# Macaron block: routed-expert feed-forward layers around a selective state-space scan

A Trainium2 kernel in raw Bass, and a series of changes to it. Each change is traced through the code, then its result is given.

The kernel normalises token rows, routes each token to one expert, adds a shared expert, runs a selective state-space scan over each sequence, and then repeats the expert layer. Each engine runs its own program, and counting semaphores are the only order between them. In the expert phase the sync queue loads sorted token tiles and stores results, the tensor engine transposes and multiplies into PSUM banks `H`, `T` and `Y`, the scalar engine applies tanh and copies, and the vector engine forms the hidden values and copies `Y` into four slots of `y_sb`. In the scan phase the tensor engine spreads one row of B and C per step into `PB` and `PC`, the vector engine forms `dbx` and scans it, gpsimd multiplies by C, and the tensor engine accumulates into `YA`. The scan buffers `da`, `dbx`, `hs`, `gs` and `c_sb` have two slots chosen by step parity; `PB` and `PC` are one bank each.

## The inputs

The reference program's inputs, by name, type and shape:

~~~text
L0_attn_x: float32 [4, 512, 256]
L0_attn_W_x: float32 [96, 256]
L0_attn_W_dt: float32 [256, 64]
L0_attn_b_dt: float32 [256]
L0_attn_A_log: float32 [256, 16]
L0_attn_D: float32 [256]
L0_ffn_router_w: float32 [256, 8]
L0_ffn_gate_w: float32 [8, 256, 256]
L0_ffn_up_w: float32 [8, 256, 256]
L0_ffn_down_w: float32 [8, 256, 256]
L0_ffn_shared_gate_w: float32 [256, 256]
L0_ffn_shared_up_w: float32 [256, 256]
L0_ffn_shared_down_w: float32 [256, 256]
~~~

## The kernel

This version passes the check below.

~~~python
from contextlib import ExitStack
import concourse.bass as bass
from concourse import mybir
ALU = mybir.AluOpType
ACT = mybir.ActivationFunctionType
AX = mybir.AxisListType
F32 = mybir.dt.float32
BF16 = mybir.dt.bfloat16
I32 = mybir.dt.int32
U32 = mybir.dt.uint32
P = 128
LN_EPS = 1e-5
def macaron_kernel(nc, x, w_xT, w_dtT, b_dt, a_log, d_skip, router_w, gate_w, up_w, down_w,
                   sh_gate_w, sh_up_w, sh_down_w, out):
    BATCH, L, D = x.shape
    E, _, F = gate_w.shape
    R = w_dtT.shape[0]
    N = a_log.shape[1]
    KC = D // P
    LT = L // P
    GROUPS = 2
    GB = BATCH // GROUPS
    GT = GB * LT
    GTOK = GT * P
    NR = GT + E - 1
    TS = NR + 2
    SHARED = E
    assert D == F == KC * P and L == 512 and GT == 8 and E == 8 and NR == 15 and N == 16
    x_rows = x.rearrange("b l d -> (b l) d").rearrange("(t p) d -> p t d", p=P)
    out_rows = out.rearrange("b l d -> (b l) d").rearrange("(t p) d -> p t d", p=P)
    sorted_rows = [nc.dram_tensor(f"sorted_rows{g}", [NR * P, D], F32, kind="Internal").ap() for g in range(GROUPS)]
    expert_out = [nc.dram_tensor(f"expert_out{g}", [NR * P, D], F32, kind="Internal").ap() for g in range(GROUPS)]
    with ExitStack() as ctx:
        def sb(name, shape, dt=F32):
            return ctx.enter_context(nc.sbuf_tensor(name, shape, dt))
        def sem(name):
            return ctx.enter_context(nc.semaphore(name))
        x_sb = sb("x_sb", [P, BATCH * LT, D])
        xn = [sb(f"xn{g}", [P, GT, D]) for g in range(GROUPS)]
        xnT = [sb(f"xnT{g}", [P, KC, GTOK]) for g in range(GROUPS)]
        w_gu = sb("w_gu", [P, KC, E + 1, 2 * F])
        w_dn = sb("w_dn", [P, KC, E + 1, D])
        w_rt = sb("w_rt", [P, KC, E])
        w_x = sb("w_x", [P, KC, R + 3 * 2 * N])
        w_dt = sb("w_dt", [R, D])
        b_sb = sb("b_sb", [P, KC])
        d_sb = sb("d_sb", [P, KC])
        a_in = sb("a_in", [P, KC, N])
        a_exp = sb("a_exp", [P, KC, N])
        a_neg = sb("a_neg", [P, KC, N])
        dt_sb = [sb(f"dt{g}", [P, KC, GTOK]) for g in range(GROUPS)]
        dtx = [sb(f"dtx{g}", [P, KC, GTOK]) for g in range(GROUPS)]
        bc_parts = [sb(f"bc_parts{g}", [96, GTOK], BF16) for g in range(GROUPS)]
        ident = sb("ident", [P, P])
        before = sb("before", [P, P], BF16)
        ones = sb("ones", [P, P], BF16)
        pick = sb("pick", [96, 2 * N], BF16)
        zero_row = sb("zero_row", [P, D])
        zeros = zero_row[:]
        neg_half = sb("neg_half", [P, GT])
        e_less = sb("e_less", [P, E])
        tile_no = sb("tile_no", [P, NR])
        tile_first = sb("tile_first", [P, GT])
        keep = sb("keep", [P, E, GT])
        stats = sb("stats", [P, GT, 6])
        mv = sb("mv", [P, GT, 2])
        var_eps = sb("var_eps", [P, GT])
        rstd = sb("rstd", [P, GT])
        top = sb("top", [P, GT])
        is_top = sb("is_top", [P, GT, E])
        cand = sb("cand", [P, GT, E])
        first = sb("first", [P, GT])
        onehot = sb("onehot", [P, E, GT], BF16)
        score = sb("score", [P, 3, GT])
        upto = sb("upto", [P, E, GT])
        over = sb("over", [P, E, GT])
        n_tiles = sb("n_tiles", [P, E])
        tiles_upto = sb("tiles_upto", [P, E])
        ones_e = sb("ones_e", [P, E])
        start_e = sb("start_e", [P, 2, E])
        slot_m = sb("slot_m", [P, 4, E, GT])
        slot_f = sb("slot_f", [P, GT])
        slot = [sb(f"slot{g}", [P, GT], U32) for g in range(GROUPS)]
        past = sb("past", [P, NR, E])
        expert_f = sb("expert_f", [P, NR])
        expert = [sb(f"expert{g}", [P, NR], I32) for g in range(GROUPS)]
        xg = sb("xg", [P, 4, D])
        tt = sb("tt", [P, 2, 4, P])
        th = sb("th", [P, 2, F])
        q_sb = sb("q_sb", [P, 2, F])
        h_sb = sb("h_sb", [P, 2, F])
        y_sb = sb("y_sb", [P, 4, D])
        da = sb("da", [P, 2, KC, L])
        dbx = sb("dbx", [P, 2, KC, L])
        hs = sb("hs", [P, 2, KC, L])
        gs = sb("gs", [P, 2, KC, L])
        c_sb = sb("c_sb", [P, 2, L])
        sh_th = hs[:, 0]
        sh_q = hs[:, 1]
        sh_h = gs
        rank_sb = c_sb[0:R, 0, :]
        split_r = da[:, 0, 0, :]
        sp_abs, sp_exp, sp_w, sp_ln = dbx[:, 0], dbx[:, 1], hs[:, 0], hs[:, 1]
        sp_max, sp_tmp = gs[:, 0], gs[:, 1]
        mid_part = c_sb[:, 1, :].bitcast(BF16)[:, 0:L]
        bank = [ctx.enter_context(nc.psum_tensor(f"bank{i}", [P, 512], F32)) for i in range(8)]
        H = bank[0:2]
        T, Y = bank[2], bank[3]
        PB, PC = bank[4], bank[5]
        YA = bank[6:8]
        LG = H[0][:, 0:GT * E].rearrange("p (i e) -> p i e", e=E)
        RANK = Y[:, 0:E * GT].rearrange("p (e i) -> p e i", e=E)
        COUNT = Y[:, E * GT:2 * E * GT].rearrange("p (e i) -> p e i", e=E)
        x_in = [sem(f"x_in{g}") for g in range(GROUPS)]
        small_in = sem("small_in")
        router_in = sem("router_in")
        shared_in = sem("shared_in")
        experts_in = sem("experts_in")
        zeros_set = sem("zeros_set")
        zeros_out = sem("zeros_out")
        consts = sem("consts")
        pool_chain = sem("pool_chain")
        dve_chain = sem("dve_chain")
        ln_stats, ln_rstd, ln_xn, ln_tp, ln_xnT = (sem(f"ln_{s}") for s in ("stats", "rstd", "xn", "tp", "xnT"))
        rt_logits, rt_top, rt_exp, rt_onehot, rt_count, rt_read, rt_slot, rt_expert, rt_scaled, rt_scattered = (
            sem(f"rt_{s}") for s in ("logits", "top", "exp", "onehot", "count", "read", "slot", "expert", "scaled",
                                     "scattered"))
        sh_gu, sh_tanh, sh_mul, sh_hidden, sh_y, sh_x = (
            sem(f"sh_{s}") for s in ("gu", "tanh", "mul", "hidden", "y", "x"))
        ff_gu, ff_tanh, ff_mul, ff_hidden, ff_tp, ff_tpc, ff_y, ff_yc = (
            sem(f"ff_{s}") for s in ("gu", "tanh", "mul", "hidden", "tp", "tpc", "y", "yc"))
        ff_in = [sem(f"ff_in{u}") for u in range(4)]
        ff_out = [sem(f"ff_out{u}") for u in range(4)]
        back_in = [sem(f"back_in{i}") for i in range(GT)]
        back_x = sem("back_x")
        a_ready = sem("a_ready")
        pj_bc, pj_hi, pj_split, pj_rank, pj_rankc, pj_z, pj_abs, pj_exp, pj_w, pj_ln, pj_max, pj_dt, pj_dtx, pj_xd = (
            sem(f"pj_{s}") for s in ("bc", "hi", "split", "rank", "rankc", "z", "abs", "exp", "w", "ln", "max",
                                     "dt", "dtx", "xd"))
        sc_b, sc_c, sc_cc, sc_da, sc_dbx, sc_h, sc_g, sc_tp, sc_x = (
            sem(f"sc_{s}") for s in ("b", "c", "cc", "da", "dbx", "h", "g", "tp", "x"))
        done = sem("done")
        block = ctx.enter_context(nc.Block())
        def uses(u):
            return len(range(u, NR, 4))
        @block.sync
        def _(sp):
            for g in range(GROUPS):
                sp.dma_start(x_sb[:, g * GT:(g + 1) * GT, :], x_rows[:, g * GT:(g + 1) * GT, :]).then_inc(x_in[g], 16)
                if g == 0:
                    sp.dma_start(w_rt[:], router_w.rearrange("(k p) e -> p k e", p=P)).then_inc(router_in, 16)
                    sp.dma_start(w_gu[:, :, SHARED, 0:F], sh_gate_w.rearrange("(k p) f -> p k f", p=P)).then_inc(shared_in, 16)
                    sp.dma_start(w_gu[:, :, SHARED, F:], sh_up_w.rearrange("(k p) f -> p k f", p=P)).then_inc(shared_in, 16)
                    sp.dma_start(w_dn[:, :, SHARED, :], sh_down_w.rearrange("(k p) f -> p k f", p=P)).then_inc(shared_in, 16)
            sp.wait_ge(zeros_set, 1)
            for g in range(GROUPS):
                sp.dma_start(sorted_rows[g].rearrange("(j p) d -> p j d", p=P),
                             zeros.unsqueeze(1).to_broadcast([P, NR, D])).then_inc(zeros_out, 16)
            for k in range(KC):
                for w, lo in ((gate_w, 0), (up_w, F)):
                    sp.dma_start(w_gu[:, k, 0:E, lo:lo + F],
                                 w[:, k * P:(k + 1) * P, :].rearrange("e p f -> p e f")).then_inc(experts_in, 16)
                sp.dma_start(w_dn[:, k, 0:E, :],
                             down_w[:, k * P:(k + 1) * P, :].rearrange("e p f -> p e f")).then_inc(experts_in, 16)
            sp.dma_start(w_x[:, :, 0:R], w_xT[:, 0:R].rearrange("(k p) r -> p k r", p=P)).then_inc(small_in, 16)
            for c in range(3):
                sp.dma_start(w_x[:, :, R + c * 2 * N:R + (c + 1) * 2 * N],
                             w_xT[:, R:].rearrange("(k p) r -> p k r", p=P)).then_inc(small_in, 16)
            sp.dma_start(w_dt[:], w_dtT).then_inc(small_in, 16)
            sp.dma_start(b_sb[:], b_dt).then_inc(small_in, 16)
            sp.dma_start(d_sb[:], d_skip).then_inc(small_in, 16)
            sp.dma_start(a_in[:], a_log.rearrange("(k p) n -> p k n", p=P)).then_inc(small_in, 16)
            def load(r, j0, i4=0):
                u = j0 % 4
                if j0 >= 4:
                    sp.wait_ge(ff_tp, TS * r + j0 - 3 + i4)
                elif r > 0:
                    sp.wait_ge(ff_tp, TS * r)
                sp.dma_start(xg[:, u, :], sorted_rows[r % 2][bass.ds((j0 + i4) * P, P), :]).then_inc(ff_in[u], 16)
            def store(r, j0, i4=0):
                sp.wait_ge(ff_yc, NR * r + j0 + 1 + i4)
                sp.dma_start(expert_out[r % 2][bass.ds((j0 + i4) * P, P), :], y_sb[:, j0 % 4, :]).then_inc(ff_out[j0 % 4], 16)
            for r in range(2 * GROUPS):
                sp.wait_ge(rt_scattered, 16 * GT * (r + 1))
                for j in range(4):
                    load(r, j)
                for j in (4, 5):
                    load(r, j)
                with nc.Fori(0, 5, 4, engines=[nc.sync.engine]) as i4:
                    for u in range(4):
                        load(r, 6 + u, i4)
                        store(r, u, i4)
                load(r, 14)
                for j in range(8, NR):
                    store(r, j)
                if r >= GROUPS:
                    g = r - GROUPS
                    sp.wait_ge(back_x, GT * (r + 1))
                    sp.dma_start(out_rows[:, g * GT:(g + 1) * GT, :], x_sb[:, g * GT:(g + 1) * GT, :]).then_inc(done, 16)
            sp.wait_ge(done, 16 * GROUPS)
        @block.gpsimd
        def _(pool):
            chain = [0]
            def link(ins):
                chain[0] += 1
                ins.then_inc(pool_chain, 1)
                pool.wait_ge(pool_chain, chain[0])
            nc.gpsimd.memset(zeros, 0.0).then_inc(zeros_set, 1)
            nc.gpsimd.memset(neg_half[:], -0.5)
            nc.gpsimd.memset(ident[:], 0.0)
            nc.gpsimd.memset(before[:], 1.0)
            nc.gpsimd.memset(ones[:], 1.0)
            nc.gpsimd.memset(ones_e[:], 1.0)
            nc.gpsimd.memset(keep[:], 1.0)
            nc.gpsimd.iota(e_less[:], [[1, E]], base=-E, channel_multiplier=0, allow_small_or_imprecise_dtypes=True)
            nc.gpsimd.iota(tile_no[:], [[1, NR]], base=0, channel_multiplier=0, allow_small_or_imprecise_dtypes=True)
            nc.gpsimd.iota(tile_first[:], [[P, GT]], base=0, channel_multiplier=0, allow_small_or_imprecise_dtypes=True)
            link(nc.gpsimd.memset(pick[:], 0.0))
            nc.gpsimd.affine_select(out=ident[:], in_=ident[:], compare_op=ALU.not_equal, fill=1.0, base=0,
                                    pattern=[[-1, P]], channel_multiplier=1)
            nc.gpsimd.affine_select(out=before[:], in_=before[:], compare_op=ALU.is_gt, fill=0.0, base=0,
                                    pattern=[[1, P]], channel_multiplier=-1)
            nc.gpsimd.memset(keep[:, :, 0:1], 0.0).then_inc(consts, 1)
            for c in range(3):
                pick_step = (nc.gpsimd.affine_select(out=pick[:], in_=pick[:], compare_op=ALU.not_equal, fill=1.0, base=-32 * c,
                                             pattern=[[-1, 2 * N]], channel_multiplier=1))
                if c < 2:
                    link(pick_step)
                else:
                    pick_step.then_inc(consts, 1)
            def rstd_of(c):
                pool.wait_ge(ln_stats, c + 1)
                link(nc.gpsimd.tensor_scalar(var_eps[:], mv[:, :, 1], 1.0, LN_EPS, ALU.mult, ALU.add))
                nc.gpsimd.tensor_tensor(rstd[:], var_eps[:], neg_half[:], ALU.pow).then_inc(ln_rstd, 1)
            def scatter(r):
                pool.wait_ge(rt_slot, r + 1)
                pool.wait_ge(rt_scaled, r + 1)
                if r == 0:
                    pool.wait_ge(zeros_out, 16 * GROUPS)
                for i in range(GT):
                    nc.gpsimd.indirect_dma_start(
                        out=sorted_rows[r % 2], out_offset=bass.IndirectOffsetOnAxis(ap=slot[r % 2][:, i:i + 1], axis=0),
                        in_=xn[r % 2][:, i, :], in_offset=None).then_inc(rt_scattered, 16)
            def gather(r):
                for u in range(4):
                    pool.wait_ge(ff_out[u], 16 * uses(u) * (r + 1))
                for i in range(GT):
                    nc.gpsimd.indirect_dma_start(
                        out=xn[r % 2][:, i, :], out_offset=None, in_=expert_out[r % 2],
                        in_offset=bass.IndirectOffsetOnAxis(ap=slot[r % 2][:, i:i + 1], axis=0)).then_inc(back_in[i], 16)
            def scan(b):
                def step(n0, i2=0):
                    s = N * b + n0 + i2
                    pool.wait_ge(sc_h, KC * s + KC)
                    pool.wait_ge(sc_cc, s + 1)
                    if not (b == 0 and n0 < 2):
                        pool.wait_ge(sc_tp, s - 1)
                    u = n0 % 2
                    nc.gpsimd.tensor_tensor(gs[:, u], hs[:, u], c_sb[:, u].unsqueeze(1).to_broadcast([P, KC, L]),
                                            ALU.mult).then_inc(sc_g, 1)
                step(0)
                step(1)
                with nc.Fori(0, N - 3, 2, engines=[nc.gpsimd.engine]) as i2:
                    step(2, i2)
                    step(3, i2)
            for g in range(GROUPS):
                rstd_of(g)
                scatter(g)
                gather(g)
            for g in range(GROUPS):
                rstd_of(GROUPS + g)
            for b in range(BATCH):
                scan(b)
            for g in range(GROUPS):
                rstd_of(2 * GROUPS + g)
                scatter(GROUPS + g)
                gather(GROUPS + g)
        @block.scalar
        def _(act):
            def ln_copies(c):
                for q in range(GT // 2):
                    act.wait_ge(ln_tp, (GT // 2) * c + q + 1)
                    src = (T, Y)[q % 2][:, :].rearrange("p (i k t) -> p i k t", i=2, k=KC)
                    dst = xnT[c % 2][:, :, 2 * q * P:(2 * q + 2) * P].rearrange("p k (i t) -> p i k t", i=2)
                    nc.scalar.activation(dst, src, ACT.Copy).then_inc(ln_xnT, 1)
            def shared(r):
                for u in range(4 * r, 4 * r + 4):
                    act.wait_ge(sh_gu, u + 1)
                    if u >= 2:
                        act.wait_ge(sh_mul, u - 1)
                    nc.scalar.activation(sh_th[:, u % 2], (H[0], T)[u % 2][:, :], ACT.Tanh, scale=0.5).then_inc(sh_tanh, 1)
            def routed(r):
                def tanh(j0, i4=0):
                    act.wait_ge(ff_gu, NR * r + j0 + 1 + i4)
                    if r > 0 or j0 >= 2:
                        act.wait_ge(ff_mul, NR * r + j0 - 1 + i4)
                    nc.scalar.activation(th[:, j0 % 2], H[j0 % 2][:, 0:F], ACT.Tanh, scale=0.5).then_inc(ff_tanh, 1)
                def copy(j0, i4=0, lo=0, hi=4):
                    act.wait_ge(ff_tp, TS * r + j0 + 2 + i4)
                    nc.scalar.activation(tt[:, (j0 + 1) % 2, lo:hi], T[:, lo * P:hi * P].rearrange("p (a t) -> p a t", t=P),
                                         ACT.Copy).then_inc(ff_tpc, 1)
                copy(-1, lo=2)
                tanh(0)
                copy(0, lo=2)
                tanh(1)
                copy(1)
                with nc.Fori(0, 9, 4, engines=[nc.scalar.engine]) as i4:
                    for j0 in range(2, 6):
                        tanh(j0, i4)
                        copy(j0, i4)
                tanh(14)
                copy(14, hi=2)
                copy(15, hi=2)
            def route(r):
                act.wait_ge(rt_top, r + 1)
                nc.scalar.activation(score[:, 0], top[:], ACT.Exp, scale=-1.0).then_inc(rt_exp, 1)
            def project(g):
                for b in range(GB * g, GB * g + GB):
                    ts = slice((b % GB) * L, (b % GB) * L + L)
                    act.wait_ge(pj_bc, b + 1)
                    nc.scalar.activation(bc_parts[g][:, ts], T[0:96, :], ACT.Copy).then_inc(pj_hi, 1)
                    act.wait_ge(pj_rank, b + 1)
                    nc.scalar.activation(rank_sb, H[0][0:R, :], ACT.Copy).then_inc(pj_rankc, 1)
                    for k in range(KC):
                        act.wait_ge(pj_z, KC * b + k + 1)
                        if b > 0 and k == 0:
                            act.wait_ge(pj_dt, KC * b)
                        nc.scalar.activation(sp_abs[:, k], (H[1], Y)[k][:, :], ACT.Abs, bias=b_sb[:, k:k + 1]).then_inc(pj_abs, 1)
                    act.wait_ge(pj_abs, KC * (b + 1))
                    nc.scalar.activation(sp_exp, sp_abs, ACT.Exp, scale=-1.0).then_inc(pj_exp, 1)
                    act.wait_ge(pj_w, b + 1)
                    nc.scalar.activation(sp_ln, sp_w, ACT.Ln).then_inc(pj_ln, 1)
            def scan(b):
                g, lo = b // GB, (b % GB) * L
                def step(n0, i2=0):
                    s = N * b + n0 + i2
                    u = n0 % 2
                    if not (b == 0 and n0 < 2):
                        act.wait_ge(sc_h, KC * (s - 1))
                    for k in range(KC):
                        nc.scalar.activation(da[:, u, k], dt_sb[g][:, k, lo:lo + L], ACT.Exp,
                                             scale=a_neg[:, k, bass.ds(n0 + i2, 1)]).then_inc(sc_da, 1)
                    act.wait_ge(sc_c, s + 1)
                    if not (b == 0 and n0 < 2):
                        act.wait_ge(sc_g, s - 1)
                    nc.scalar.activation(c_sb[:, u], PC[:, :], ACT.Copy).then_inc(sc_cc, 1)
                act.wait_ge(pj_dt, KC * BATCH)
                step(0)
                step(1)
                with nc.Fori(0, N - 3, 2, engines=[nc.scalar.engine]) as i2:
                    step(2, i2)
                    step(3, i2)
            act.wait_ge(small_in, 16 * 8)
            nc.scalar.activation(a_exp[:], a_in[:], ACT.Exp).then_inc(a_ready, 1)
            act.wait_ge(a_ready, 1)
            nc.scalar.activation(a_neg[:], a_exp[:], ACT.Copy, scale=-1.0).then_inc(a_ready, 1)
            for g in range(GROUPS):
                ln_copies(g)
                route(g)
                shared(g)
                routed(g)
            for g in range(GROUPS):
                ln_copies(GROUPS + g)
                project(g)
            act.wait_ge(a_ready, 2)
            for b in range(BATCH):
                scan(b)
            for g in range(GROUPS):
                ln_copies(2 * GROUPS + g)
                route(GROUPS + g)
                shared(GROUPS + g)
                routed(GROUPS + g)
        @block.tensor
        def _(pe):
            def ln_transposes(c):
                for q in range(GT // 2):
                    pe.wait_ge(ln_xn, GT * c + 2 * q + 2)
                    if q >= 2:
                        pe.wait_ge(ln_xnT, (GT // 2) * c + q - 1)
                    dst = (T, Y)[q % 2]
                    for i in range(2):
                        for k in range(KC):
                            last = nc.tensor.transpose(dst[:, (i * KC + k) * P:(i * KC + k + 1) * P],
                                                       xn[c % 2][:, 2 * q + i, k * P:(k + 1) * P], ident[:])
                    last.then_inc(ln_tp, 1)
            def route(r, c):
                pe.wait_ge(ln_xnT, (GT // 2) * (c + 1))
                for i in range(GT):
                    for k in range(KC):
                        last = nc.tensor.matmul(LG[:, i, :], xnT[r % 2][:, k, i * P:(i + 1) * P], w_rt[:, k, :],
                                                start=(k == 0), stop=(k == KC - 1))
                last.then_inc(rt_logits, 1)
            def count(r):
                pe.wait_ge(rt_onehot, r + 1)
                flat = onehot[:].rearrange("p e i -> p (e i)")
                nc.tensor.matmul(Y[:, 0:E * GT], before[:], flat, start=True, stop=True)
                nc.tensor.matmul(Y[:, E * GT:2 * E * GT], ones[:], flat, start=True, stop=True).then_inc(rt_count, 1)
            def shared(r):
                g = r % 2
                for c2 in range(GB):
                    rhs = [xnT[g][:, k, c2 * L:(c2 + 1) * L] for k in range(KC)]
                    for fo in range(KC):
                        u = 4 * r + 2 * c2 + fo
                        if fo == 0 and c2 == 0:
                            pe.wait_ge(rt_onehot, r + 1)
                        if fo == 0 and c2 > 0:
                            pe.wait_ge(sh_x, GT * r + LT)
                        if fo == 1 and c2 == 0:
                            pe.wait_ge(rt_read, r + 1)
                        for w, dst in ((0, (H[0], T)[fo]), (F, (H[1], Y)[fo])):
                            for k in range(KC):
                                last = nc.tensor.matmul(dst[:, :], w_gu[:, k, SHARED, w + fo * P:w + (fo + 1) * P], rhs[k],
                                                        start=(k == 0), stop=(k == KC - 1))
                        last.then_inc(sh_gu, 1)
                        if c2 == 0 and fo == 0:
                            count(r)
                    pe.wait_ge(sh_hidden, 4 * r + 2 * c2 + 2)
                    for q in range(LT):
                        if q >= 2:
                            pe.wait_ge(sh_x, GT * r + LT * c2 + q - 1)
                        for k in range(KC):
                            last = nc.tensor.matmul(H[q % 2][:, 0:D], sh_h[:, c2, k, q * P:(q + 1) * P], w_dn[:, k, SHARED, :],
                                                    start=(k == 0), stop=(k == KC - 1))
                        last.then_inc(sh_y, 1)
            def routed(r):
                g = r % 2
                def gate_up(j0, i4=0):
                    e = pe.value_load(expert[g][0:1, bass.ds(j0 + i4, 1)], min_val=0, max_val=E - 1)
                    pe.wait_ge(ff_tpc, TS * r + j0 + 1 + i4)
                    if j0 >= 2:
                        pe.wait_ge(ff_hidden, NR * r + j0 - 1 + i4)
                    for k in range(KC):
                        last = nc.tensor.matmul(H[j0 % 2][:, :], tt[:, j0 % 2, 2 + k], w_gu[:, k, bass.ds(e, 1), :].squeeze(1),
                                                start=(k == 0), stop=(k == KC - 1))
                    last.then_inc(ff_gu, 1)
                def turn(j0, i4=0):
                    if j0 >= 0:
                        pe.wait_ge(ff_tpc, TS * r + j0 + 1 + i4)
                    if j0 >= 1:
                        pe.wait_ge(ff_hidden, NR * r + j0 + i4)
                        for k in range(KC):
                            last = nc.tensor.transpose(T[:, k * P:(k + 1) * P], h_sb[:, (j0 - 1) % 2, k * P:(k + 1) * P], ident[:])
                    if j0 + 1 < NR:
                        u = (j0 + 1) % 4
                        pe.wait_ge(ff_in[u], 16 * (uses(u) * r + (j0 + 1) // 4 + 1) + 4 * i4)
                        for k in range(KC):
                            last = nc.tensor.transpose(T[:, (2 + k) * P:(3 + k) * P], xg[:, u, k * P:(k + 1) * P], ident[:])
                    last.then_inc(ff_tp, 1)
                def down(j0, i4=0):
                    e = pe.value_load(expert[g][0:1, bass.ds(j0 + i4, 1)], min_val=0, max_val=E - 1)
                    pe.wait_ge(ff_tpc, TS * r + j0 + 3 + i4)
                    pe.wait_ge(ff_yc, NR * r + j0 + i4)
                    for k in range(KC):
                        last = nc.tensor.matmul(Y[:, 0:D], tt[:, j0 % 2, k], w_dn[:, k, bass.ds(e, 1), :].squeeze(1),
                                                start=(k == 0), stop=(k == KC - 1))
                    last.then_inc(ff_y, 1)
                pe.wait_ge(rt_expert, r + 1)
                if r == 0:
                    pe.wait_ge(experts_in, 16 * 3 * KC)
                turn(-1)
                pe.wait_ge(sh_x, GT * (r + 1))
                gate_up(0)
                turn(0)
                gate_up(1)
                turn(1)
                with nc.Fori(0, 9, 4, engines=[nc.tensor.engine]) as i4:
                    for j0 in range(2, 6):
                        gate_up(j0, i4)
                        turn(j0, i4)
                        down(j0 - 2, i4)
                gate_up(14)
                turn(14)
                down(12)
                turn(15)
                down(13)
                down(14)
            def project(g):
                c = GROUPS + g
                for b in range(GB * g, GB * g + GB):
                    lo = (b % GB) * L
                    pe.wait_ge(ln_xnT, (GT // 2) * c + GT // 2)
                    if b > 0:
                        pe.wait_ge(pj_split, b)
                        pe.wait_ge(pj_max, KC * b)
                    for k in range(KC):
                        last = nc.tensor.matmul(T[0:96, :], w_x[:, k, R:], xnT[g][:, k, lo:lo + L], start=(k == 0), stop=(k == KC - 1))
                    last.then_inc(pj_bc, 1)
                    for k in range(KC):
                        last = nc.tensor.matmul(H[0][0:R, :], w_x[:, k, 0:R], xnT[g][:, k, lo:lo + L], start=(k == 0), stop=(k == KC - 1))
                    last.then_inc(pj_rank, 1)
                    pe.wait_ge(pj_rankc, b + 1)
                    for k in range(KC):
                        nc.tensor.matmul((H[1], Y)[k][:, :], w_dt[:, k * P:(k + 1) * P], rank_sb, start=True, stop=True).then_inc(pj_z, 1)
            def scan(b):
                g, lo = b // GB, (b % GB) * L
                def spread(n0, i2=0):
                    s = N * b + n0 + i2
                    for dst, m, used, signal in ((PB, 0, sc_dbx, sc_b), (PC, N, sc_cc, sc_c)):
                        if not (b == 0 and n0 == 0):
                            pe.wait_ge(used, s)
                        nc.tensor.matmul(dst[:, :], pick[:, bass.ds(m + n0 + i2, 1)].to_broadcast([96, P]), bc_parts[g][:, lo:lo + L],
                                         start=True, stop=True).then_inc(signal, 1)
                def add(n0, i2=0):
                    pe.wait_ge(sc_g, N * b + n0 + 1 + i2)
                    for k in range(KC):
                        for i in range(LT):
                            last = nc.tensor.matmul(YA[k][:, i * P:(i + 1) * P], gs[:, n0 % 2, k, i * P:(i + 1) * P], ident[:],
                                                    start=False, stop=(n0 == N - 1), is_transpose=True, skip_group_check=True)
                    last.then_inc(sc_tp, 1)
                spread(0)
                spread(1)
                if b > 0:
                    pe.wait_ge(sc_x, KC * b)
                for k in range(KC):
                    for i in range(LT):
                        nc.tensor.matmul(YA[k][:, i * P:(i + 1) * P], xnT[g][:, k, lo + i * P:lo + (i + 1) * P], ident[:],
                                         start=(i == 0), stop=False, is_transpose=True, skip_group_check=True)
                with nc.Fori(0, N - 3, 2, engines=[nc.tensor.engine]) as i2:
                    for u in range(2):
                        spread(2 + u, i2)
                        add(u, i2)
                add(N - 2)
                add(N - 1)
            pe.wait_ge(consts, 1)
            pe.wait_ge(router_in, 16)
            for g in range(GROUPS):
                if g > 0:
                    pe.wait_ge(ff_yc, NR * g)
                ln_transposes(g)
                route(g, g)
                if g == 0:
                    pe.wait_ge(shared_in, 16 * 3)
                shared(g)
                routed(g)
            pe.wait_ge(ff_yc, NR * GROUPS)
            pe.wait_ge(small_in, 16 * 8)
            for g in range(GROUPS):
                if g > 0:
                    pe.wait_ge(pj_split, GB * g)
                    pe.wait_ge(pj_max, KC * GB * g)
                ln_transposes(GROUPS + g)
                project(g)
            pe.wait_ge(pj_split, BATCH)
            pe.wait_ge(pj_max, KC * BATCH)
            pe.wait_ge(pj_xd, BATCH)
            pe.wait_ge(consts, 2)
            for b in range(BATCH):
                scan(b)
            for g in range(GROUPS):
                if g > 0:
                    pe.wait_ge(ff_yc, NR * (GROUPS + g))
                ln_transposes(2 * GROUPS + g)
                route(GROUPS + g, 2 * GROUPS + g)
                shared(GROUPS + g)
                routed(GROUPS + g)
        @block.vector
        def _(dve):
            chain = [0]
            def link(ins):
                chain[0] += 1
                ins.then_inc(dve_chain, 1)
                dve.wait_ge(dve_chain, chain[0])
            def norm(c):
                g = c % 2
                for i in range(GT):
                    last = nc.vector.bn_stats(stats[:, i], x_sb[:, g * GT + i, :])
                link(last)
                for i in range(GT):
                    last = nc.vector.bn_aggr(mv[:, i], stats[:, i])
                last.then_inc(ln_stats, 1)
                dve.wait_ge(ln_rstd, c + 1)
                dve.wait_ge(ln_stats, c + 1)
                for i in range(GT):
                    nc.vector.tensor_scalar(xn[g][:, i], x_sb[:, g * GT + i, :], mv[:, i, 0:1], rstd[:, i:i + 1],
                                            ALU.subtract, ALU.mult).then_inc(ln_xn, 1)
            def route(r, c):
                g = r % 2
                dve.wait_ge(rt_logits, r + 1)
                nc.vector.tensor_reduce(top[:], LG, AX.X, ALU.max).then_inc(rt_top, 1)
                dve.wait_ge(rt_top, r + 1)
                link(nc.vector.tensor_tensor(is_top[:], LG, top[:].unsqueeze(2).to_broadcast([P, GT, E]), ALU.is_equal))
                e_row = e_less[:].unsqueeze(1).to_broadcast([P, GT, E])
                link(nc.vector.tensor_tensor(cand[:], is_top[:], e_row, ALU.mult))
                link(nc.vector.tensor_reduce(first[:], cand[:], AX.X, ALU.min))
                nc.vector.tensor_tensor(onehot[:], e_less[:].unsqueeze(2).to_broadcast([P, E, GT]),
                                        first[:].unsqueeze(1).to_broadcast([P, E, GT]), ALU.is_equal).then_inc(rt_onehot, 1)
                dve.wait_ge(rt_exp, r + 1)
                link(nc.vector.tensor_scalar(score[:, 1], score[:, 0], 1.0, None, ALU.add))
                link(nc.vector.reciprocal(score[:, 2], score[:, 1]))
                dve.wait_ge(ln_tp, (GT // 2) * (c + 1))
                for i in range(GT):
                    last = nc.vector.tensor_scalar(xn[g][:, i], xn[g][:, i], score[:, 2, i:i + 1], None, ALU.mult)
                last.then_inc(rt_scaled, 1)
                dve.wait_ge(rt_count, r + 1)
                flat = "p e i -> p (e i)"
                link(nc.vector.tensor_tensor_scan(upto[:].rearrange(flat), keep[:].rearrange(flat),
                                                  COUNT.rearrange(flat), 0.0, ALU.mult, ALU.add))
                nc.vector.tensor_tensor(slot_m[:, 0], upto[:], COUNT, ALU.subtract)
                link(nc.vector.tensor_tensor(over[:], upto[:, :, GT - 1:GT].to_broadcast([P, E, GT]),
                                             tile_first[:].unsqueeze(1).to_broadcast([P, E, GT]), ALU.is_gt))
                nc.vector.tensor_tensor(slot_m[:, 1], slot_m[:, 0], RANK, ALU.add).then_inc(rt_read, 1)
                link(nc.vector.tensor_reduce(n_tiles[:], over[:], AX.X, ALU.add))
                link(nc.vector.tensor_tensor_scan(tiles_upto[:], ones_e[:], n_tiles[:], 0.0, ALU.mult, ALU.add))
                link(nc.vector.tensor_tensor(start_e[:, 0], tiles_upto[:], n_tiles[:], ALU.subtract))
                link(nc.vector.tensor_scalar(start_e[:, 1], start_e[:, 0], float(P), None, ALU.mult))
                link(nc.vector.tensor_tensor(slot_m[:, 2], slot_m[:, 1], start_e[:, 1].unsqueeze(2).to_broadcast([P, E, GT]), ALU.add))
                link(nc.vector.tensor_tensor(slot_m[:, 3], slot_m[:, 2], onehot[:], ALU.mult))
                link(nc.vector.tensor_reduce(slot_f[:], slot_m[:, 3].rearrange("p e i -> p i e"), AX.X, ALU.add))
                nc.vector.tensor_copy(slot[g][:], slot_f[:]).then_inc(rt_slot, 1)
                link(nc.vector.tensor_tensor(past[:], tiles_upto[:].unsqueeze(1).to_broadcast([P, NR, E]),
                                             tile_no[:].unsqueeze(2).to_broadcast([P, NR, E]), ALU.is_le))
                link(nc.vector.tensor_reduce(expert_f[:], past[:], AX.X, ALU.add))
                nc.vector.tensor_scalar(expert[g][:], expert_f[:], float(E - 1), None, ALU.min).then_inc(rt_expert, 1)
            def shared(r):
                g = r % 2
                for c2 in range(GB):
                    for fo in range(KC):
                        u = 4 * r + 2 * c2 + fo
                        dve.wait_ge(sh_tanh, u + 1)
                        nc.vector.scalar_tensor_tensor(out=sh_q[:, fo], in0=sh_th[:, fo], scalar=1.0, in1=(H[0], T)[fo][:, :],
                                                       op0=ALU.add, op1=ALU.mult).then_inc(sh_mul, 1)
                        dve.wait_ge(sh_mul, u + 1)
                        if r > 0 and fo == 0:
                            dve.wait_ge(sh_y, GT * (r - 1) + LT * (c2 + 1))
                        nc.vector.tensor_tensor(sh_h[:, c2, fo], sh_q[:, fo], (H[1], Y)[fo][:, :], ALU.mult).then_inc(sh_hidden, 1)
                    for q in range(LT):
                        i = g * GT + LT * c2 + q
                        dve.wait_ge(sh_y, GT * r + LT * c2 + q + 1)
                        nc.vector.scalar_tensor_tensor(out=x_sb[:, i], in0=H[q % 2][:, 0:D], scalar=0.25, in1=x_sb[:, i],
                                                       op0=ALU.mult, op1=ALU.add).then_inc(sh_x, 1)
            def routed(r):
                def hidden(j0, i4=0):
                    u = j0 % 2
                    dve.wait_ge(ff_tanh, NR * r + j0 + 1 + i4)
                    nc.vector.scalar_tensor_tensor(out=q_sb[:, u], in0=th[:, u], scalar=1.0, in1=H[u][:, 0:F],
                                                   op0=ALU.add, op1=ALU.mult).then_inc(ff_mul, 1)
                    dve.wait_ge(ff_mul, NR * r + j0 + 1 + i4)
                    if j0 >= 2:
                        dve.wait_ge(ff_tp, TS * r + j0 + 1 + i4)
                    nc.vector.tensor_tensor(h_sb[:, u], q_sb[:, u], H[u][:, F:], ALU.mult).then_inc(ff_hidden, 1)
                def result(j0, i4=0):
                    u = j0 % 4
                    dve.wait_ge(ff_y, NR * r + j0 + 1 + i4)
                    if r > 0 or j0 >= 4:
                        dve.wait_ge(ff_out[u], 16 * (uses(u) * r + j0 // 4) + 4 * i4)
                    nc.vector.tensor_copy(y_sb[:, u], Y[:, 0:D]).then_inc(ff_yc, 1)
                for j in range(6):
                    hidden(j)
                    if j >= 2:
                        result(j - 2)
                with nc.Fori(0, 5, 4, engines=[nc.vector.engine]) as i4:
                    for j0 in range(6, 10):
                        hidden(j0, i4)
                        result(j0 - 2, i4)
                hidden(14)
                result(12)
                result(13)
                result(14)
            def combine(r):
                g = r % 2
                dve.wait_ge(sh_x, GT * (r + 1))
                for i in range(GT):
                    dve.wait_ge(back_in[i], 16 * (r + 1))
                    nc.vector.scalar_tensor_tensor(out=x_sb[:, g * GT + i], in0=xn[g][:, i], scalar=0.25, in1=x_sb[:, g * GT + i],
                                                   op0=ALU.mult, op1=ALU.add).then_inc(back_x, 1)
            def project(g):
                for b in range(GB * g, GB * g + GB):
                    ts = slice((b % GB) * L, (b % GB) * L + L)
                    dve.wait_ge(pj_hi, b + 1)
                    link(nc.vector.tensor_tensor(split_r[0:96], T[0:96, :], bc_parts[g][:, ts], ALU.subtract))
                    nc.vector.tensor_copy(bc_parts[g][32:64, ts], split_r[32:64])
                    link(nc.vector.tensor_copy(mid_part[64:96], split_r[64:96]))
                    nc.vector.tensor_tensor(bc_parts[g][64:96, ts], split_r[64:96], mid_part[64:96], ALU.subtract).then_inc(pj_split, 1)
                    dve.wait_ge(pj_exp, b + 1)
                    nc.vector.tensor_scalar(sp_w, sp_exp, 1.0, None, ALU.add).then_inc(pj_w, 1)
                    for k in range(KC):
                        nc.vector.tensor_scalar(sp_max[:, k], (H[1], Y)[k][:, :], b_sb[:, k:k + 1], 0.0, ALU.add, ALU.max).then_inc(pj_max, 1)
                    dve.wait_ge(pj_w, b + 1)
                    link(nc.vector.scalar_tensor_tensor(out=sp_tmp, in0=sp_w, scalar=-1.0, in1=sp_exp, op0=ALU.add, op1=ALU.subtract))
                    dve.wait_ge(pj_max, KC * (b + 1))
                    link(nc.vector.tensor_tensor(sp_tmp, sp_max, sp_tmp, ALU.subtract))
                    dve.wait_ge(pj_ln, b + 1)
                    nc.vector.tensor_tensor(dt_sb[g][:, :, ts], sp_ln, sp_tmp, ALU.add).then_inc(pj_dt, KC)
                    dve.wait_ge(pj_dt, KC * (b + 1))
                    nc.vector.tensor_tensor(dtx[g][:, :, ts], dt_sb[g][:, :, ts], xnT[g][:, :, ts], ALU.mult).then_inc(pj_dtx, 1)
                    dve.wait_ge(pj_dtx, b + 1)
                    for k in range(KC):
                        last = nc.vector.tensor_scalar(xnT[g][:, k, ts], xnT[g][:, k, ts], d_sb[:, k:k + 1], None, ALU.mult)
                    last.then_inc(pj_xd, 1)
            def scan(b):
                g, lo = b // GB, (b % GB) * L
                def product(n0, i2=0):
                    s = N * b + n0 + i2
                    dve.wait_ge(sc_b, s + 1)
                    if not (b == 0 and n0 < 2):
                        dve.wait_ge(sc_h, KC * (s - 1))
                    nc.vector.tensor_tensor(dbx[:, n0 % 2], dtx[g][:, :, lo:lo + L],
                                            PB[:, :].unsqueeze(1).to_broadcast([P, KC, L]), ALU.mult).then_inc(sc_dbx, 1)
                def states(n0, i2=0):
                    s = N * b + n0 + i2
                    u = n0 % 2
                    for k in range(KC):
                        dve.wait_ge(sc_dbx, s + 1)
                        if not (b == 0 and n0 < 2):
                            dve.wait_ge(sc_g, s - 1)
                        dve.wait_ge(sc_da, KC * s + k + 1)
                        nc.vector.tensor_tensor_scan(hs[:, u, k], da[:, u, k], dbx[:, u, k], 0.0, ALU.mult, ALU.add).then_inc(sc_h, 1)
                        if k == 0 and n0 < N - 1:
                            product(n0 + 1, i2)
                product(0)
                states(0)
                if b > 0:
                    add_y(b - 1)
                states(1)
                with nc.Fori(0, N - 5, 2, engines=[nc.vector.engine]) as i2:
                    states(2, i2)
                    states(3, i2)
                states(N - 2)
                states(N - 1)
            def add_y(b):
                dve.wait_ge(sc_tp, N * (b + 1))
                for k in range(KC):
                    rows = x_sb[:, b * LT:(b + 1) * LT, k * P:(k + 1) * P]
                    nc.vector.tensor_tensor(rows, rows, YA[k][:, :].rearrange("p (i d) -> p i d", i=LT), ALU.add).then_inc(sc_x, 1)
            dve.wait_ge(consts, 1)
            for g in range(GROUPS):
                dve.wait_ge(x_in[g], 16)
                norm(g)
                route(g, g)
                shared(g)
                routed(g)
                combine(g)
            dve.wait_ge(back_x, GT * GROUPS)
            dve.wait_ge(small_in, 16 * 8)
            for g in range(GROUPS):
                norm(GROUPS + g)
                project(g)
            dve.wait_ge(pj_dtx, BATCH)
            for b in range(BATCH):
                scan(b)
            add_y(BATCH - 1)
            dve.wait_ge(sc_x, KC * BATCH)
            for g in range(GROUPS):
                norm(2 * GROUPS + g)
                route(GROUPS + g, 2 * GROUPS + g)
                shared(GROUPS + g)
                routed(GROUPS + g)
                combine(GROUPS + g)
_NAMES = ['x', 'W_x', 'W_dt', 'b_dt', 'A_log', 'D', 'router_w', 'gate_w', 'up_w', 'down_w',
          'shared_gate_w', 'shared_up_w', 'shared_down_w']
def kernel(**inputs):
    import numpy as np
    import concourse.bacc as bacc
    from concourse.bass_utils import run_bass_kernel_spmd
    nc = bacc.Bacc("TRN2", target_bir_lowering=False, num_devices=1)
    arrays, args = {}, []
    for name in _NAMES:
        full = next(k for k in inputs if k in ("L0_attn_" + name, "L0_ffn_" + name))
        a = np.asarray(inputs[full])
        if name in ("W_x", "W_dt"):
            a = a.T
        if name in ("b_dt", "D"):
            a = a.reshape(-1, P).T
        a = np.ascontiguousarray(a)
        arrays["in_" + name] = a
        args.append(nc.dram_tensor("in_" + name, a.shape, mybir.dt.from_np(a.dtype), kind="ExternalInput").ap())
    shape = np.asarray(inputs["L0_attn_x"]).shape
    out = nc.dram_tensor("out", shape, F32, kind="ExternalOutput").ap()
    macaron_kernel(nc, *args, out)
    r = run_bass_kernel_spmd(nc, [arrays], core_ids=[0])
    return r.results[0]["out"]
~~~

## The check

Each version is built for the chip and then run in the instruction-level simulator with its race detector on. The run must end, and the outputs must be finite and agree with the reference within bounds. A version can fail by a data race (a PSUM bank conflict among them), a semaphore race, a deadlock, NaN or inf, wrong values, a read of memory that it has not written, or a refusal by the build. The simulator fills memory that was never written with NaN and refuses most reads of bytes that still belong to an earlier tile.

## Change 1, to the kernel above

~~~diff
--- before.py
+++ after.py
@@ -711,10 +711,13 @@
                 states(0)
                 if b > 0:
                     add_y(b - 1)
+                product(2)
                 states(1)
                 with nc.Fori(0, N - 5, 2, engines=[nc.vector.engine]) as i2:
-                    states(2, i2)
-                    states(3, i2)
+                    for u in range(2):
+                        product(3 + u, i2)
+                        states(2 + u, i2)
+                product(N - 1)
                 states(N - 2)
                 states(N - 1)
             def add_y(b):
~~~

The change issues `product(2)` before `states(1)`, one `product` ahead of each `states` in the loop and `product(N - 1)` after it, leaving the body of `states` as it was. Two things are to be checked: whether `sc_dbx` rises exactly once per scan step, and whether `PB` still holds the step's own row whenever a `product` for that step reads it.

In the first batch the vector program issues `product(0)`, then `states(0)`, whose unchanged body issues `product(n0 + 1, i2)`, here `product(1)`. The added line issues `product(2)`, and `states(1)` issues `product(2)` again after its `k == 0` scan. Each copy carries `.then_inc(sc_dbx, 1)`. Steps 2 to 15 all get two copies, so `sc_dbx` rises 30 times for 16 steps.

`spread` for step 3 may overwrite `PB` once `sc_dbx` is 3. The first copy of `product(2)` already supplies that, so `PB` can change under the second copy.

Both copies write `dbx[:, 0]` behind the same waits, `sc_b` at 3 and `sc_h` at 2. The only `sc_dbx` wait between them is that of `states(1)`, for 2, which `product(0)` and `product(1)` satisfy. The VectorE page of the Trainium skill says that the drain between vector instructions is not a data-visibility fence. With no semaphore wait on the first copy, the second write of `dbx` races with it. This is met before the `PB` fault, because the step 3 `spread` stands behind `add(0)` and its `sc_g` wait, while the two copies are one scan apart.

Verdict: it fails with a data race.

Result: the version failed with a data race.

~~~text
RaceCondition: Single-core race (core 0)
WRITE(dbx) without proper synchronization with prior op WRITE(dbx) which is DVE instruction #351, but this WRITE is only synchronized with DVE instructions through #350.
Prior Instruction I-4980 : DVE TensorTensor wait:S[sc_h]>=2 out=[dt.float32@dbx_set:[[2048, 128], [1, 1024]]] in=[dt.float32@dtx0_set:[[2048, 128], [1024, 2], [1, 512]], dt.float32@bank4_set:[[512, 128], [0, 2], [1, 512]]] op=AluOpType.mult  update:S[sc_dbx]++1
Current Instruction I-4986 : DVE TensorTensor wait:S[sc_h]>=2 out=[dt.float32@dbx_set:[[2048, 128], [1, 1024]]] in=[dt.float32@dtx0_set:[[2048, 128], [1024, 2], [1, 512]], dt.float32@bank4_set:[[512, 128], [0, 2], [1, 512]]] op=AluOpType.mult  update:S[sc_dbx]++1
~~~

## Change 2, to the kernel above

~~~diff
--- before.py
+++ after.py
@@ -178,7 +178,7 @@
                     sp.wait_ge(ff_tp, TS * r)
                 sp.dma_start(xg[:, u, :], sorted_rows[r % 2][bass.ds((j0 + i4) * P, P), :]).then_inc(ff_in[u], 16)
             def store(r, j0, i4=0):
-                sp.wait_ge(ff_yc, NR * r + j0 + 1 + i4)
+                sp.wait_ge(ff_yc, 1 + NR * r + j0 + 1 + i4)
                 sp.dma_start(expert_out[r % 2][bass.ds((j0 + i4) * P, P), :], y_sb[:, j0 % 4, :]).then_inc(ff_out[j0 % 4], 16)
             for r in range(2 * GROUPS):
                 sp.wait_ge(rt_scattered, 16 * GT * (r + 1))
@@ -449,7 +449,7 @@
                 def down(j0, i4=0):
                     e = pe.value_load(expert[g][0:1, bass.ds(j0 + i4, 1)], min_val=0, max_val=E - 1)
                     pe.wait_ge(ff_tpc, TS * r + j0 + 3 + i4)
-                    pe.wait_ge(ff_yc, NR * r + j0 + i4)
+                    pe.wait_ge(ff_yc, 1 + NR * r + j0 + i4)
                     for k in range(KC):
                         last = nc.tensor.matmul(Y[:, 0:D], tt[:, j0 % 2, k], w_dn[:, k, bass.ds(e, 1), :].squeeze(1),
                                                 start=(k == 0), stop=(k == KC - 1))
@@ -525,7 +525,7 @@
             pe.wait_ge(router_in, 16)
             for g in range(GROUPS):
                 if g > 0:
-                    pe.wait_ge(ff_yc, NR * g)
+                    pe.wait_ge(ff_yc, 1 + NR * g)
                 ln_transposes(g)
                 route(g, g)
                 if g == 0:
@@ -722,6 +722,7 @@
                 for k in range(KC):
                     rows = x_sb[:, b * LT:(b + 1) * LT, k * P:(k + 1) * P]
                     nc.vector.tensor_tensor(rows, rows, YA[k][:, :].rearrange("p (i d) -> p i d", i=LT), ALU.add).then_inc(sc_x, 1)
+            nc.vector.memset(first[:], 0.0).then_inc(ff_yc, 1)
             dve.wait_ge(consts, 1)
             for g in range(GROUPS):
                 dve.wait_ge(x_in[g], 16)
~~~

The change adds a vector `memset` of `first` that increments `ff_yc` once at the start, and raises by one the `ff_yc` thresholds in `store`, `down` and the first tensor-engine group loop. Two things are to be checked: whether `result` has copied `Y` before any later `ln_transposes` overwrites it, and whether each `store` starts only after its slot of `y_sb` is written.

`result` reads `Y` and adds one to `ff_yc`, 15 times per group, and the `memset` adds one more. A count of M + 1 therefore means that at least M results are done. Before `ln_transposes(1)` the tensor engine waits for 1 + 15 = 16, the whole first group. The waits left at 30 and 45 each allow one result to be missing. There the `ln_xn` wait inside `ln_transposes` decides: it needs `norm(2)` or `norm(5)`, which stand on the vector queue behind the `back_in` waits of `combine`. Those need `gather`, which waits for every `ff_out` count, including the last `store` of the group. That `store` waits for 31 or 46, the last `result`. `Y` is copied before it is overwritten.

`store` waits for `1 + NR * r + j0 + 1 + i4`, which is the `memset` plus every result through its own tile. `down` waits for all earlier results before it writes `Y`, and each `result` waits for its `down`, so results finish in tile order. The slot `j0 % 4` is written when its `store` starts.

Verdict: it passes the check.

Result: the version passed the check.

## Change 3, on top of change 2

~~~diff
--- before.py
+++ after.py
@@ -532,7 +532,7 @@
                     pe.wait_ge(shared_in, 16 * 3)
                 shared(g)
                 routed(g)
-            pe.wait_ge(ff_yc, NR * GROUPS)
+            pe.wait_ge(ff_yc, 1 + NR * GROUPS)
             pe.wait_ge(small_in, 16 * 8)
             for g in range(GROUPS):
                 if g > 0:
@@ -548,7 +548,7 @@
                 scan(b)
             for g in range(GROUPS):
                 if g > 0:
-                    pe.wait_ge(ff_yc, NR * (GROUPS + g))
+                    pe.wait_ge(ff_yc, 1 + NR * (GROUPS + g))
                 ln_transposes(2 * GROUPS + g)
                 route(GROUPS + g, 2 * GROUPS + g)
                 shared(GROUPS + g)
~~~

The change raises by one the two remaining tensor-engine waits on `ff_yc`, before the projection phase and before the second group of the last phase. Two things are to be checked: whether every `ff_yc` threshold can be reached by the increments of `result` plus the one of the `memset`, and whether the `memset` of `first` is ordered before `route` writes and reads `first`.

The vector program starts with the `memset`, which has no wait in front of it, and then runs 15 results in each of four groups, so `ff_yc` ends at 61. The last `store` waits for 1 + 45 + 14 + 1 = 61. `down(j0)` waits for `1 + NR * r + j0`: the `memset` plus results whose `down` stands earlier on the tensor queue, reaching 60 for the last tile. The tensor-engine waits between groups are now 16, 31 and 46, placed after one, two and three groups have issued all their `down` calls. Every threshold equals the increments of earlier work, so none waits on something behind itself.

`first` is written by the `memset` and by the `tensor_reduce` in `route`, and read by the `onehot` instruction. Between `memset` and `tensor_reduce` stand eight `bn_stats` with a `link` wait on the last, and further linked instructions. The VectorE page of the Trainium skill states that a semaphore removes a stale same-engine read-after-write, and the `link` wait stands between the two writes in the same way. `link` around the `tensor_reduce` then makes `onehot` wait for the new `first`.

Verdict: it passes the check.

Result: the version passed the check.

## Change 4, to the kernel above

~~~diff
--- before.py
+++ after.py
@@ -722,6 +722,7 @@
                 for k in range(KC):
                     rows = x_sb[:, b * LT:(b + 1) * LT, k * P:(k + 1) * P]
                     nc.vector.tensor_tensor(rows, rows, YA[k][:, :].rearrange("p (i d) -> p i d", i=LT), ALU.add).then_inc(sc_x, 1)
+            nc.vector.memset(first[:], 0.0).then_inc(ff_yc, 1)
             dve.wait_ge(consts, 1)
             for g in range(GROUPS):
                 dve.wait_ge(x_in[g], 16)
~~~

The change adds, at the start of the vector program, a `memset` of `first` that increments `ff_yc` once, and leaves every wait on `ff_yc` as it was. Two things are to be checked: whether the wait in `store` guarantees that its slot of `y_sb` has been written, and whether the wait in `down` guarantees that `result` has copied the previous tile out of `Y`.

`store(0, 0)` waits for `ff_yc` at `NR * r + j0 + 1 + i4`, which is 1. The `memset` is the first vector instruction and supplies that 1 without any tile being computed. On the sync queue the `store` follows `load(r, 6 + u, i4)`, which waits for `ff_tp` at 3, the count after `turn(1)`. On the tensor queue `gate_up(2)`, `turn(2)` and only then `down(0)` follow `turn(1)`, and `result(0)` waits for `down(0)`. When the `store` passes its waits, nothing requires `result(0)` to have written `y_sb[:, 0, :]`. No earlier line writes that slot either, so the DMA reads bytes never written.

`down(1)` waits for `ff_yc` at 1, which the `memset` alone satisfies too. Its other waits, with those of `gate_up(3)` and `turn(3)` ahead of it, reach `copy(2)` and `hidden(2)`, and `hidden(2)` precedes `result(0)` on the vector queue. `down(1)` can therefore overwrite `Y` while `result(0)` reads it. That fault comes later, because `store(0, 0)` is released while `down(0)` is still ahead on the tensor queue.

Verdict: it reads memory that it has not written, or goes out of bounds.

Result: the version read memory that it had not written, or went out of bounds.

~~~text
RuntimeError: Attempt to read data for sbuf tensor y_sb (id: 66) accessed memory that's uninitialized
~~~

## Change 5, to the kernel above

~~~diff
--- before.py
+++ after.py
@@ -699,22 +699,24 @@
                 def states(n0, i2=0):
                     s = N * b + n0 + i2
                     u = n0 % 2
-                    for k in range(KC):
-                        dve.wait_ge(sc_dbx, s + 1)
-                        if not (b == 0 and n0 < 2):
-                            dve.wait_ge(sc_g, s - 1)
+                    dve.wait_ge(sc_dbx, s + 1)
+                    if not (b == 0 and n0 < 2):
+                        dve.wait_ge(sc_g, s - 1)
+                    for k in range(KC):
                         dve.wait_ge(sc_da, KC * s + k + 1)
                         nc.vector.tensor_tensor_scan(hs[:, u, k], da[:, u, k], dbx[:, u, k], 0.0, ALU.mult, ALU.add).then_inc(sc_h, 1)
-                        if k == 0 and n0 < N - 1:
-                            product(n0 + 1, i2)
                 product(0)
+                product(1)
                 states(0)
                 if b > 0:
                     add_y(b - 1)
+                product(2)
                 states(1)
-                with nc.Fori(0, N - 5, 2, engines=[nc.vector.engine]) as i2:
-                    states(2, i2)
-                    states(3, i2)
+                with nc.Fori(0, N - 4, 2, engines=[nc.vector.engine]) as i2:
+                    for u in range(2):
+                        product(3 + u, i2)
+                        states(2 + u, i2)
+                product(N - 1)
                 states(N - 2)
                 states(N - 1)
             def add_y(b):
~~~

The change takes `product` out of `states`, issues it from `scan` ahead of the previous step's `states`, moves two waits out of the `k` loop and sets the loop bound to `N - 4`. Two things are to be checked: whether each `product` waits only on signals that need no later vector instruction, and whether every step gets exactly one `product` and one `states`, with `dbx` slots rewritten only after use.

The vector order in a batch is `product(0)`, `product(1)`, `states(0)`, `add_y` from the second batch on, `product(2)`, `states(1)`, then `product(t)` ahead of `states(t - 1)`. `product(t)` waits on `sc_h` for the states through t - 2, already issued. Its `sc_b` comes from `spread(t)`, which waits for `product(t - 1)` and stands behind `add(t - 3)`, which needs `states(t - 3)` and nothing later on the vector queue. For t = 2 in later batches the transposes ahead of `spread(2)` wait for `sc_x`, and `add_y(b - 1)` precedes `product(2)`. No `product` needs a later vector instruction.

The kernel's loops set their end one above the last value, `N - 5` = 11 for `i2` = 10, as for an exclusive end; with it `N - 4` = 12 gives the same six trips, `i2` = 0 to 10. They issue products 3 to 14 and states 2 to 13; the lines around them supply the rest, 16 of each. `product(t)` rewrites `dbx[:, t % 2]` after `sc_h` shows `states(t - 2)` done. `spread(t + 1)` waits for `sc_dbx` at t + 1, so `product(t)` finishes before `product(t + 1)` starts and the count identifies the step. The two moved waits do not depend on `k`.

Verdict: it passes the check.

Result: the version passed the check.

## Change 6, on top of change 3

~~~diff
--- before.py
+++ after.py
@@ -548,7 +548,7 @@
                 scan(b)
             for g in range(GROUPS):
                 if g > 0:
-                    pe.wait_ge(ff_yc, 1 + NR * (GROUPS + g))
+                    pe.wait_ge(ff_yc, NR * (GROUPS + g))
                 ln_transposes(2 * GROUPS + g)
                 route(GROUPS + g, 2 * GROUPS + g)
                 shared(GROUPS + g)
~~~

The change lowers by one the tensor engine's `ff_yc` threshold before the second group of the last phase, leaving the other `ff_yc` waits and the `memset` increment in place. Two things are to be checked: whether the last `result` of the preceding group has read `Y` before `ln_transposes` writes it, and whether the thresholds in `store` and `down` match the count that includes the `memset`.

After the group r = 2, `ff_yc` reaches 1 + 45 = 46, so the lowered wait for 45 can pass with one `result` outstanding. `ln_transposes(5)` then writes `T` for q = 0 and `Y` for q = 1, behind waits for `ln_xn` at 42 and 44. `norm` calls 0 to 4 supply 40, so both need `norm(5)`. On the vector queue `norm(5)` stands after `combine(2)`, which waits for each `back_in[i]` at 48. The last 16 of each come from `gather(2)`, issued after `ff_out[2]` reaches 16 * 4 * 3 = 192, which includes the store of tile 14. That `store` waits for `ff_yc` at 1 + 30 + 14 + 1 = 46. The last `result` has therefore read `Y` before `ln_transposes(5)` touches it.

`store` waits for `1 + NR * r + j0 + 1 + i4`: one for the `memset` and one for every result through its own tile. `down` waits for `1 + NR * r + j0 + i4`: the `memset` and every earlier result. Both match the count, so each `y_sb` slot is written before its store, and `Y` is copied before the next `down`.

Verdict: it passes the check.

Result: the version passed the check.

## Change 7, on top of change 3

~~~diff
--- before.py
+++ after.py
@@ -532,7 +532,7 @@
                     pe.wait_ge(shared_in, 16 * 3)
                 shared(g)
                 routed(g)
-            pe.wait_ge(ff_yc, 1 + NR * GROUPS)
+            pe.wait_ge(ff_yc, NR * GROUPS)
             pe.wait_ge(small_in, 16 * 8)
             for g in range(GROUPS):
                 if g > 0:
~~~

The change lowers by one the tensor engine's `ff_yc` threshold before the projection phase, leaving the other `ff_yc` waits and the `memset` increment in place. Two things are to be checked: whether the `ff_yc` waits elsewhere count the `memset` increment consistently, and whether the `ln_xn` wait in `ln_transposes(GROUPS + g)` places its first write of `Y` after the last `result` of the routed phase.

`ff_yc` counts the `memset` once and each `result` once. `store` waits for `1 + NR * r + j0 + 1 + i4`, the `memset` plus all results through its own tile. `down` waits for `1 + NR * r + j0 + i4`, the `memset` plus all earlier results. The group waits in the first and last phases are 1 + 15 = 16 and 1 + 45 = 46, whole groups. These all carry the same extra one. The wait before the projection phase, 30, lacks it and can pass with the last of 30 results outstanding.

`ln_transposes(2)` waits for `ln_xn` at 18 before writing `T` and at 20 before its first write of `Y`. The first two `norm` calls supply 16, so `norm(2)` is needed. The vector program puts `dve.wait_ge(back_x, GT * GROUPS)` ahead of it, for 16, which needs all of `combine(1)`. `combine(1)` waits for `gather(1)`, and `gather(1)` waits for `ff_out[2]` at 16 * 4 * 2 = 128, including the store of tile 14. That `store` waits for `ff_yc` at 1 + 15 + 14 + 1 = 31, the last `result`. Its read of `Y` is complete before the new write.

Verdict: it passes the check.

Result: the version passed the check.
